# A change to a kernel

A Trainium2 kernel in raw Bass. Each change is traced through the code before it is run; then its result is given, and at the end why.

## The inputs

From the reference program:

~~~python
kernel_name = 'mk_seq_preln_d1_jaxref_r8_251525'
_drawn_inputs = setup_inputs
def setup_inputs(seed: int=0):
    np.random.seed(seed)
    _w = jnp.asarray
    def _L0_attn_setup():
        import jax, jax.numpy as jnp
        import numpy as np
        B, S, IN_DIM, D_MODEL, NUM_HEADS = (4, 256, 128, 128, 16)
        HEAD_DIM = D_MODEL // NUM_HEADS
        CAUSAL = True
        NEG = -9000000000000000.0
        def _xavier(key, shape):
            fan_out, fan_in = shape
            limit = (6.0 / (fan_in + fan_out)) ** 0.5
            return jax.random.uniform(key, shape, jnp.float32, -limit, limit)
        key = jax.random.key(seed)
        ks = jax.random.split(key, 5)
        x = jax.random.normal(ks[0], (B, S, IN_DIM), jnp.float32)
        Wq = _xavier(ks[1], (D_MODEL, IN_DIM))
        Wk = _xavier(ks[2], (D_MODEL, IN_DIM))
        Wv = _xavier(ks[3], (D_MODEL, IN_DIM))
        Wo = _xavier(ks[4], (D_MODEL, D_MODEL))
        bq = jnp.zeros((D_MODEL,), jnp.float32)
        bk = jnp.zeros((D_MODEL,), jnp.float32)
        bv = jnp.zeros((D_MODEL,), jnp.float32)
        bo = jnp.zeros((D_MODEL,), jnp.float32)
        return {'x': x, 'Wq': Wq, 'bq': bq, 'Wk': Wk, 'bk': bk, 'Wv': Wv, 'bv': bv, 'Wo': Wo, 'bo': bo}
    _L0_attn_in = _L0_attn_setup()
    def _L0_ffn_setup():
        import jax, jax.numpy as jnp
        import numpy as np
        B, S, H, I, E = (2, 512, 128, 64, 8)
        key = jax.random.key(seed)
        ks = jax.random.split(key, 5)
        scale_h = 1.0 / np.sqrt(H)
        scale_i = 1.0 / np.sqrt(I)
        return {'hidden_states': jax.random.normal(ks[0], (B, S, H), dtype=jnp.float32), 'gate_w': jax.random.normal(ks[1], (E, H), dtype=jnp.float32) * scale_h, 'w_gate': jax.random.normal(ks[2], (E, I, H), dtype=jnp.float32) * scale_h, 'w_up': jax.random.normal(ks[3], (E, I, H), dtype=jnp.float32) * scale_h, 'w_down': jax.random.normal(ks[4], (E, H, I), dtype=jnp.float32) * scale_i}
    _L0_ffn_in = _L0_ffn_setup()
    _d = {'L0_attn_x': _L0_attn_in['x'], 'L0_attn_Wq': _L0_attn_in['Wq'], 'L0_attn_bq': _L0_attn_in['bq'], 'L0_attn_Wk': _L0_attn_in['Wk'], 'L0_attn_bk': _L0_attn_in['bk'], 'L0_attn_Wv': _L0_attn_in['Wv'], 'L0_attn_bv': _L0_attn_in['bv'], 'L0_attn_Wo': _L0_attn_in['Wo'], 'L0_attn_bo': _L0_attn_in['bo'], 'L0_ffn_gate_w': _L0_ffn_in['gate_w'], 'L0_ffn_w_gate': _L0_ffn_in['w_gate'], 'L0_ffn_w_up': _L0_ffn_in['w_up'], 'L0_ffn_w_down': _L0_ffn_in['w_down']}
    _x0 = _d['L0_attn_x']
    _d['L0_attn_x'] = jax.random.normal(jax.random.fold_in(jax.random.key(seed), 1), (4, 1024, 128), dtype=_x0.dtype)
    del _x0
    return _d
def setup_inputs(seed=0):
    import zlib
    import numpy as np
    out = dict(_drawn_inputs(seed))
    spreads = {'L0_attn_bq': (0.0, 0.1),
     'L0_attn_bk': (0.0, 0.1),
     'L0_attn_bv': (0.0, 0.1),
     'L0_attn_bo': (0.0, 0.1)}
    factors = {}
    for name, (base, spread) in spreads.items():
        noise = np.random.default_rng([zlib.crc32(name.encode()), seed]).standard_normal(out[name].shape)
        drawn = base * np.exp(spread * noise) if base else spread * noise
        out[name] = jnp.asarray(drawn.astype(out[name].dtype))
    for name, factor in factors.items():
        out[name] = (out[name] * factor).astype(out[name].dtype)
    return out
~~~

## The kernel

This version passes the check below. Parts that the changes do not touch are left out, as marked.

~~~python
import concourse.bass as bass
from concourse import mybir
from contextlib import ExitStack
FP32 = mybir.dt.float32
BF16 = mybir.dt.bfloat16
ALU = mybir.AluOpType
ACT = mybir.ActivationFunctionType
AX = mybir.AxisListType
P = 128
BATCH, SEQ, DIM = 4, 1024, 128
HEADS, HD = 16, 8
EXPERTS, INNER = 8, 64
PAIRS = EXPERTS // 2
HALF = 512
TPH = HALF // P
TILES = BATCH * SEQ // P
STEPS = BATCH * SEQ // HALF
GH = 4
UNITS = BATCH * HEADS // GH
UPB = UNITS // BATCH
PART_ROWS = ((0, 3), (3, 2), (5, 1))
ROWS = 6 * HD
ROWS_M = ROWS + 3
INV_COLS = HEADS * SEQ // P
EPS = 1e-5
SCALE = float(HD) ** -0.5
MASKED = -1e30
LOWEST = -3e38
SLOTS = [(c, j, max(0, P * j - HALF * c), HALF - max(0, P * j - HALF * c))
         for c in range(2) for j in range(TPH * (c + 1))]
DIAG = [i for i, (c, j, _, _) in enumerate(SLOTS) if j >= TPH * c]
LAST = {c: max(i for i, s in enumerate(SLOTS) if s[0] == c) for c in range(2)}
LOADS = [(i, rg, s, 1) for i, sl in enumerate(SLOTS) if sl[3] > HALF // 2 for s in range(2) for rg in range(2)]
LOADS += [(i, rg, 0, 2) for i, sl in enumerate(SLOTS) if sl[3] <= HALF // 2 for rg in range(2)]
LOADS.sort(key=lambda l: (l[0], l[2], l[1]))
NL = len(LOADS)
SLOT_LOADS = [[n for n, l in enumerate(LOADS) if l[0] == i] for i in range(len(SLOTS))]
PIECES = []
PIECES.append((P, 0, [(qt, s, P * qt, True) for qt in (0, 4) for s in range(2)]))
PIECES.append((2 * P, 0, [(1, s, 0, True) for s in range(2)]))
PIECES.append((P, 0, [(qt, s, P * qt, True) for qt in (2, 6) for s in range(2)]))
PIECES.append((2 * P, 1, [(2, s, 0, False) for s in range(2)]))
PIECES += [(HALF, 0, [(3, s, 0, True)]) for s in range(2)]
NC0 = len(PIECES)
PIECES.append((2 * P, 0, [(5, s, HALF, True) for s in range(2)]))
PIECES.append((2 * P, 1, [(6, s, HALF, False) for s in range(2)]))
PIECES += [(HALF, 0, [(7, s, HALF, True)]) for s in range(2)]
PIECES += [(HALF, 2, [(qt, s, 0, False)]) for qt in range(4, 8) for s in range(2)]
NP = len(PIECES)
ORDER = "PSSPVSSVaSSPSSPSVSSPVSPSSSPSVSSPSPSVVSPSSPVSPSSVbSSPSPVSSSPVSPSSPSSSPSVS"
LATE = 3
NB = 4
def unit_order(u):
    out = []
    seen = {"S": 0, "V": 0, "P": 0}
    for letter in ORDER:
        n = seen.get(letter, 0)
        seen[letter] = n + 1
        if letter == "S":
            out.append(("load", u, n))
        elif letter == "V":
            if n >= LATE:
                out.append(("values", u, n - LATE))
            elif u:
                out.append(("values", u - 1, len(SLOTS) - LATE + n))
        elif letter == "a":
            out.append(("turn", u, 1))
        elif u + 1 < UNITS:
            out.append(("piece", u + 1, n) if letter == "P" else ("turn", u + 1, 0))
    assert seen["S"] == NL and seen["V"] == len(SLOTS) and seen["P"] == NP
    if u == UNITS - 1:
        out += [("values", u, len(SLOTS) - LATE + n) for n in range(LATE)]
    return out
STAGES = ("xn_t", "q", "k", "v")
def stages(b):
    return [("xn_t", b, 0), ("q", b, 0), ("k", b, 0), ("xn_t", b, 1), ("v", b, 0), ("q", b, 1), ("k", b, 1),
            ("v", b, 1)]
EARLY = stages(1) + stages(2) + stages(3)
LEAD = EARLY[:4]
for n in range(NP):
    LEAD.append(("piece", 0, n))
    if n == NC0 + 2:
        LEAD.append(("turn", 0, 0))
    LEAD += EARLY[4 + n:5 + n] if n < 7 else EARLY[2 * n - 3:2 * n - 1]
ORDERS = [unit_order(u) for u in range(UNITS)]
USES = [e for e in LEAD + [e for o in ORDERS for e in o] if e[0] in ("piece", "turn")]
USE = {e: r for r, e in enumerate(USES)}
def slot_at(u, i):
    return u * len(SLOTS) + i
def load_at(u, n):
    return u * NL + n
def slot_loaded(u, i):
    return load_at(u, SLOT_LOADS[i][-1]) + 1
def diag_at(u, i):
    return u * len(DIAG) + DIAG.index(i) + 1
def layer_kernel(nc, x, wq_t, wk_t, wv_t, wo_t, bq, bk, bv, bo, gate_t, wg_t, wu_t, wd_t, out):
    split = nc.dram_tensor("split_parts", (2, 3, UNITS, HD, GH * SEQ), BF16, kind="Internal").ap()
    inverse = nc.dram_tensor("inverse_sums", (UNITS * GH, SEQ), FP32, kind="Internal").ap()
    sums = nc.dram_tensor("value_sums", (UNITS, GH, HD + 1, SEQ), FP32, kind="Internal").ap()
    x_tiles = x.rearrange("b (n p) f -> p (b n) f", p=P)
    out_tiles = out.rearrange("b (n p) f -> p (b n) f", p=P)
    ctx = ExitStack()
    with ctx:
        def sb(name, shape, dt=FP32):
            return ctx.enter_context(nc.sbuf_tensor(name, shape, dt))
        def sem(name):
            return ctx.enter_context(nc.semaphore(name))
# ... lines 108 to 112 left out
        w_d = sb("w_d", [P, PAIRS, DIM])
        b_qk = sb("b_qk", [P, 2])
        b_v = sb("b_v", [P, 1])
        b_o = sb("b_o", [P, DIM])
        ident = sb("ident", [P, P])
        ident_b = sb("ident_b", [P, P], BF16)
        pick = sb("pick", [P, 2, P], BF16)
        shade = sb("shade", [P, 2, P], BF16)
# ... lines 121 to 123 left out
        x_sb = sb("x_sb", [P, TILES, DIM])
        v_all = sb("v_all", [P, BATCH, SEQ // P, UPB * GH, HD + 1])
        stats = sb("stats", [P, 2, TPH, 6])
        moments = sb("moments", [P, 2, TPH, 2])
# ... lines 128 to 133 left out
        xn_t = sb("xn_t", [P, 2, HALF])
        qk = sb("qk", [P, 3, 2, 2, HALF])
        rest = sb("rest", [P, 2, 2, HALF])
        part = sb("part", [P, 2, 2, 3, HALF], BF16)
        q_rows = sb("q_rows", [P, 3, 2, SEQ], BF16)
        k_rows = sb("k_rows", [P, 3, 2, SEQ], BF16)
        prob = sb("prob", [P, NB, GH, HALF])
        top_p = sb("top_p", [P, 3, SEQ // P, GH])
        top = sb("top", [P, 2, TPH, GH])
        top_rest = sb("top_rest", [P, 2, TPH, GH])
        top_part = sb("top_part", [P, 2, TPH, 2, 3, 2], BF16)
        top_rows = sb("top_rows", [12, 2, HALF], BF16)
        sum_sb = sb("sum_sb", [P, 2, HALF])
        numer, denom = qk[:, 0, 0, :, :], qk[:, 0, 1, :, :]
        attn = rest[:, 0, :, :]
        inv = sb("inv", [P, BATCH, INV_COLS])
# ... lines 150 to 159 left out
        ps = ctx.enter_context(nc.psum_tensor("ps", [P, 8, HALF], FP32))
        BANK_V = 3
        BANK_PROJ, BANK_TURN, BANK_ROUTE, BANK_GATE, BANK_UP, BANK_DOWN = 5, 6, 7, (0, 1), (2, 4), 3
        def pair_banks(r):
            return slice(4 + 2 * (r % 2), 6 + 2 * (r % 2))
        def pair_of(name):
            return [sem(name + "_0"), sem(name + "_1")]
# ... lines 167 to 169 left out
        bias_mm = sem("bias_mm")
        bias_set = sem("bias_set")
        qkv_in = sem("qkv_in")
        x_in = [sem(f"x_in_{n}") for n in range(STEPS)]
# ... lines 174 to 179 left out
        xn_set = pair_of("xn_set")
        turned = pair_of("turned")
        xn_t_set = pair_of("xn_t_set")
        q_mm = pair_of("q_mm")
        k_mm = pair_of("k_mm")
        v_mm = pair_of("v_mm")
        qk_set = pair_of("qk_set")
        part2_set = sem("part2_set")
        part3_set = pair_of("part3_set")
# ... lines 189 to 191 left out
        pool_chain = sem("pool_chain")
        rows_in = [sem(f"rows_in_{k}") for k in range(3)]
        top_in = [[sem(f"top_in_{k}_{c}") for c in range(2)] for k in range(3)]
        load_mm = sem("load_mm")
# ... lines 196 to 222 left out
        xs_set = sem("xs_set")
        xs_turned = sem("xs_turned")
        xs_t_set = sem("xs_t_set")
        gate_mm = sem("gate_mm")
        up_mm = sem("up_mm")
        silu_set = sem("silu_set")
        hidden_set = sem("hidden_set")
        down_mm = sem("down_mm")
        y_set = sem("y_set")
        y_out = pair_of("y_out")
        def hold(eng, s, value):
            if value > 0:
                eng.wait_ge(s, value)
        class Chain:
            def __init__(self, eng, s):
                self.eng, self.s, self.n = eng, s, 0
            def link(self, ins):
                self.n += 1
                ins.then_inc(self.s, 1)
                self.eng.wait_ge(self.s, self.n)
        def load_half(eng, u, rg):
            k = u % 3
            heads = slice(2 * rg * SEQ, (2 * rg + 2) * SEQ)
            for first_row, n in PART_ROWS:
                q_part = {3: 0, 2: 1, 1: 2}[n]
                rows = slice(64 * rg + first_row * HD, 64 * rg + (first_row + n) * HD)
                eng.dma_start(q_rows[rows, k, :, :].rearrange("p s t -> p (s t)"),
                              split[0, q_part:q_part + 1, u, :, heads].to_broadcast((n, HD, 2 * SEQ))
                              ).then_inc(rows_in[k], 16)
                eng.dma_start(k_rows[rows, k, :, :].rearrange("p s t -> p (s t)"),
                              split[1, 0:n, u, :, heads]).then_inc(rows_in[k], 16)
        FRONT = (4, 7, 8)
        block = ctx.enter_context(nc.Block())
        @block.sync
        def _(sp):
            def load_x(n):
                sp.dma_start(x_sb[:, n * TPH:(n + 1) * TPH, :],
                             x_tiles[:, n * TPH:(n + 1) * TPH, :]).then_inc(x_in[n], 16)
            load_x(0)
            load_x(1)
            for dst, src in ((w_qkv[:, 0, :], wq_t), (w_qkv[:, 1, :], wk_t), (w_qkv[:, 2, :], wv_t),
                             (b_qk[:, 0:1], bq), (b_qk[:, 1:2], bk)):
                sp.dma_start(dst, src).then_inc(qkv_in, 16)
            for dst, src in ((b_v[:], bv), (w_o[:], wo_t), (b_o[:], bo.to_broadcast((P, DIM)))):
                sp.dma_start(dst, src).then_inc(bias_in, 16)
            for n in range(2, STEPS):
                load_x(n)
            def send_parts(b, h, units=range(UPB)):
                sp.wait_ge(part3_set[h], b + 1)
                rows = UPB * b + units.start, UPB * b + units.stop
                sp.dma_start(split[:, :, rows[0]:rows[1], :, :]
                             .rearrange("s n u d (g t) -> (u d g) (s n) t", g=GH)
                             [:, :, h * HALF:(h + 1) * HALF],
                             part[32 * units.start:32 * units.stop, h, :, :, :].rearrange("p s n t -> p (s n) t")
                             ).then_inc(split_out[h], 16)
            def load_rows(u):
                for rg in range(2 if u else 1):
                    load_half(sp, u, rg)
            def send_top(u, c):
                k = u % 3
                sp.wait_ge(use_free, USE["turn", u, c] + 1)
                for rg in range(2):
                    sp.dma_start(q_rows[64 * rg + ROWS:64 * rg + ROWS_M, k, :, c * HALF:(c + 1) * HALF],
                                 top_rows[6 * rg:6 * rg + 6, c, :]).then_inc(top_in[k][c], 16)
            def send_sums(u, c):
                sp.wait_ge(sum_set, 2 * u + c + 1)
                for g in range(GH):
                    sp.dma_start(sums[u, g, :, c * HALF:(c + 1) * HALF],
                                 sum_sb[32 * g:32 * g + HD + 1, c, :]).then_inc(sum_out[c], 16)
            for h in range(2):
                send_parts(0, h, range(0, 1))
# ... lines 294 to 303 left out
            for dst, src in ((w_gate[:], gate_t), (w_g[:], wg_t), (w_u[:], wu_t),
                             (w_d[:], wd_t.rearrange("(q r) f -> r q f", q=PAIRS))):
                sp.dma_start(dst, src).then_inc(weights_in, 16)
            def step(u, between=None):
                send_top(u, 1)
                if u:
# ... lines 310 to 325 left out
            def load_sums(b):
                sp.dma_start(inv[:, b, :], sums[b * UPB:(b + 1) * UPB, :, HD, :]
                             .rearrange("u g (c t) -> (u g) c t", t=INV_COLS)).then_inc(sums_in, 16)
            def store_inverse(b):
                sp.dma_start(inverse[b * HEADS:(b + 1) * HEADS, :]
                             .rearrange("h (c t) -> h c t", t=INV_COLS), inv[:, b, :]).then_inc(inv_out, 16)
            def load_attn(b, h):
                tokens = slice(h * HALF, (h + 1) * HALF)
                sp.dma_start(numer[:, h, :], sums[b * UPB:(b + 1) * UPB, :, 0:HD, tokens]
                             .rearrange("u g d t -> (u g) d t")).then_inc(attn_in[h], 16)
                sp.dma_start(denom[:, h, :], inverse[b * HEADS:(b + 1) * HEADS, None, tokens]
                             .to_broadcast((HEADS, HD, HALF))).then_inc(attn_in[h], 16)
            def first_attn():
                sp.wait_ge(inv_out, 16)
                load_attn(0, 0)
                load_attn(0, 1)
                for b in range(1, BATCH - 1):
                    store_inverse(b)
# ... lines 344 to 357 left out
            def store(b, h):
                sp.wait_ge(y_set, b * 2 + h + 1)
                sp.dma_start(out_tiles[:, b * (2 * TPH) + h * TPH:b * (2 * TPH) + (h + 1) * TPH, :],
                             y[:, h, :, :]).then_inc(y_out[h], 16)
            def reload(b):
                for h in range(2):
                    sp.wait_ge(attn_set, b * 2 + h + 1)
                    load_attn(b + 1, h)
                    store(b, h)
# ... lines 367 to 378 left out
        def _(pool):
            chain = Chain(pool, pool_chain)
            g = nc.gpsimd
            chain.link(g.memset(ident[:], 0.0))
            chain.link(g.affine_select(out=ident[:], in_=ident[:], pattern=[[-1, P]], base=0,
                                       channel_multiplier=1, compare_op=ALU.not_equal, fill=1.0))
            g.tensor_copy(ident_b[:], ident[:]).then_inc(const_set, 1)
            g.memset(minus_half[:], -0.5).then_inc(const_set, 1)
            def rsqrt(h, dst_sem):
                chain.link(g.tensor_scalar(spread[:, h, :], moments[:, h, :, 1], EPS, None, ALU.add))
                g.tensor_tensor(rstd[:, h, :], spread[:, h, :], minus_half[:, 0:TPH], ALU.pow).then_inc(dst_sem, 1)
            def rsqrt1(n, steps):
                pool.wait_ge(moments_set, n + steps)
                dst = spread1[:, n:n + steps, :].rearrange("p n i -> p (n i)")
                chain.link(g.tensor_scalar(dst, moments1[:, n:n + steps, :, 1].rearrange("p n i -> p (n i)"),
                                           EPS, None, ALU.add))
                g.tensor_tensor(rstd1[:, n:n + steps, :].rearrange("p n i -> p (n i)"), dst,
                                minus_half[:, 0:steps * TPH], ALU.pow).then_inc(rstd_set, 1)
            pool.wait_ge(const_set, 2)
            rsqrt1(0, 1)
            rsqrt1(1, 1)
            chain.link(g.memset(pick[:], 0.0))
            chain.link(g.memset(shade[:], 0.0))
            for rg in range(2):
                rows = slice(64 * rg, 64 * rg + 64)
                for e in range(2):
                    chain.link(g.affine_select(out=pick[rows, e, :], in_=pick[rows, e, :], pattern=[[-1, P]],
                                               base=64 * e, channel_multiplier=1, compare_op=ALU.not_equal,
                                               fill=1.0))
                    chain.link(g.affine_select(out=shade[rows, e, :], in_=shade[rows, e, :], pattern=[[-1, P]],
                                               base=64 * e, channel_multiplier=1, compare_op=ALU.is_ge,
                                               fill=MASKED))
            g.memset(v_all[:, :, :, :, HD:HD + 1], 1.0).then_inc(v_ones_set, 1)
            rsqrt1(2, 2)
            pool.wait_ge(part2_set, 1)
            g.tensor_tensor(part[:, 0, :, 2, :], rest[:, 0, :, :], part[:, 0, :, 1, :],
                            ALU.subtract).then_inc(part3_set[0], 1)
            for e in range(EXPERTS):
                last = g.memset(ramp[:, :, e:e + 1], float(EXPERTS - e))
            last.then_inc(const_set, 1)
            chain.link(g.memset(shut[:], MASKED))
            chain.link(g.affine_select(out=shut[:], in_=shut[:], pattern=[[1, EXPERTS * INNER]], base=0,
                                       channel_multiplier=-INNER, compare_op=ALU.is_ge, fill=0.0))
            g.affine_select(out=shut[:], in_=shut[:], pattern=[[-1, EXPERTS * INNER]], base=INNER - 1,
# ... lines 423 to 425 left out
            def scale(b):
                pool.wait_ge(rstd_set, b + 2)
                for h in range(2):
                    pool.wait_ge(turned[h], b)
                    for i in range(TPH):
                        n = 2 * b + h
                        last = g.tensor_scalar(xn[:, h, i, :], x_sb[:, n * TPH + i, :], moments1[:, n, i, 0:1],
                                               rstd1[:, n, i:i + 1], ALU.subtract, ALU.mult)
                    last.then_inc(xn_set[h], 1)
            def take_rest(b, h):
                pool.wait_ge(qk_set[h], 2 * b + 2)
                pool.wait_ge(split_out[h], 16 * (b + 1))
                chain.link(g.tensor_copy(part[:, h, :, 0, :], qk[:, b % 3, h, :, :]))
                chain.link(g.tensor_tensor(rest[:, h, :, :], qk[:, b % 3, h, :, :], part[:, h, :, 0, :], ALU.subtract))
            def take_parts(b, h):
                chain.link(g.tensor_copy(part[:, h, :, 1, :], rest[:, h, :, :]))
                g.tensor_tensor(part[:, h, :, 2, :], rest[:, h, :, :], part[:, h, :, 1, :],
                                ALU.subtract).then_inc(part3_set[h], 1)
            scale(2)
            scale(3)
            def split_top(u, c):
                pool.wait_ge(top_set, 2 * u + c + 1)
                if u:
                    pool.wait_ge(use_mm, USE["turn", u - 1, c] + 1)
                src = top[:, c].rearrange("p i (r s) -> p i r s", r=2)
                rest_of = top_rest[:, c].rearrange("p i (r s) -> p i r s", r=2)
                parts = top_part[:, c]
                chain.link(g.tensor_copy(parts[:, :, :, 0, :], src))
                chain.link(g.tensor_tensor(rest_of, src, parts[:, :, :, 0, :], ALU.subtract))
                chain.link(g.tensor_copy(parts[:, :, :, 1, :], rest_of))
                g.tensor_tensor(parts[:, :, :, 2, :], rest_of, parts[:, :, :, 1, :],
                                ALU.subtract).then_inc(top_part_set, 1)
            split_top(0, 0)
            def add_bo(i):
                for j in range(TPH):
                    last = g.tensor_tensor(x_sb[:, i * TPH + j, :], x_sb[:, i * TPH + j, :], b_o[:], ALU.add)
                last.then_inc(bo_added, 1)
            take_rest(1, 0)
            take_parts(1, 0)
            split_top(0, 1)
            pool.wait_ge(bias_set, 1)
            def spare(u):
                b, k = divmod(u, UPB)
# ... lines 469 to 480 left out
                elif u <= UPB * (BATCH - 1):
                    for n in range(2):
                        add_bo(2 * (u - UPB * (BATCH - 2) - 1) + n)
            def step(u, between=None):
                for i in range(len(SLOTS)):
                    if between:
# ... lines 487 to 499 left out
            def weigh(b, h):
                pool.wait_ge(attn_in[h], b * 32 + 32)
                g.tensor_tensor(attn[:, h, :], numer[:, h, :], denom[:, h, :], ALU.mult).then_inc(attn_set, 1)
            def rsqrt3(n, h):
                pool.wait_ge(moments3, n)
                rsqrt(h, rstd3)
            def lead_in(i):
                if i == FRONT[0]:
                    weigh(0, 0)
                    weigh(0, 1)
                    rsqrt3(1, 0)
            for u in range(UNITS - 1):
                step(u)
            step(UNITS - 1, lead_in)
            rsqrt3(2, 1)
            for b in range(BATCH - 1):
                for h in range(2):
                    weigh(b + 1, h)
                    rsqrt3(b * 2 + h + 3, h)
        @block.scalar
        def _(act):
            a = nc.scalar
            act.wait_ge(qkv_in, 16 * 5)
            def made(e, s):
                act.wait_ge(s[e[2]], e[1] + 1)
                return {"xn_t": 0, "q": 1, "k": 2, "v": 3}[e[0]] + (4 * e[2] if e[1] == 0 else 0)
            def copy_xn(b, h):
                bank = made(("xn_t", b, h), turned)
                hold(act, v_mm[h], b)
                a.activation(xn_t[:, h, :], ps[:, bank, :], ACT.Copy).then_inc(xn_t_set[h], 1)
            def copy_side(b, h, side):
                bank = made(("qk"[side], b, h), (q_mm, k_mm)[side])
                if b == 3:
                    act.wait_ge(part3_set[h], 1)
                done = a.activation(qk[:, b % 3, h, side, :], ps[:, bank, :], ACT.Identity, bias=b_qk[:, side:side + 1])
                if b:
                    done.then_inc(qk_set[h], 1)
            def first_part(h):
                for side in range(2):
                    a.activation(part[:, h, side, 0, :], ps[:, 4 * h + 1 + side, :], ACT.Identity,
                                 bias=b_qk[:, side:side + 1]).then_inc(qk_set[h], 1)
            def copy_v(b, h):
                bank = made(("v", b, h), v_mm)
                a.activation(v_all[:, b, h * TPH:(h + 1) * TPH, :, 0:HD],
                             ps[:, bank, :].rearrange("p (j g d) -> p j g d", j=TPH, d=HD),
                             ACT.Copy).then_inc(v_set[h], 1)
            def take(e):
                if e[0] == "xn_t":
                    copy_xn(e[1], e[2])
                elif e[0] in "qk":
                    copy_side(e[1], e[2], "qk".index(e[0]))
                else:
                    copy_v(e[1], e[2])
            for h in range(2):
                copy_xn(0, h)
                copy_side(0, h, 0)
                copy_side(0, h, 1)
                first_part(h)
            copy_v(0, 0)
            copy_v(0, 1)
            for e in EARLY[:4]:
                take(e)
            for h in range(2):
                act.wait_ge(split_out[h], 16)
            act.wait_ge(k_rows_set, 1)
            load_half(act, 0, 1)
            for e in EARLY[4:]:
                take(e)
            def take_sums(u, c):
                act.wait_ge(values_mm, slot_at(u, LAST[c]) + 1)
                hold(act, sum_out[c], 64 * u)
                a.activation(sum_sb[:, c, :], ps[:, BANK_V, :], ACT.Copy).then_inc(sum_set, 1)
            def step(u, between=None):
                for n, (i, rg, s, heads) in enumerate(LOADS):
                    cols = SLOTS[i][3]
                    act.wait_ge(load_mm, load_at(u, n) + 1)
                    if n == SLOT_LOADS[i][0]:
                        hold(act, values_mm, slot_at(u, i) - NB + 1)
                    g0 = 2 * rg + s
                    a.activation(prob[:, i % NB, g0:g0 + heads, 0:cols],
                                 ps[:, load_at(u, n) % 3, 0:heads * cols].rearrange("p (s t) -> p s t", s=heads),
                                 ACT.Exp, scale=SCALE).then_inc(exp_done, 1)
                    if n == SLOT_LOADS[i][-1]:
                        if i == 1 and u:
                            take_sums(u - 1, 1)
                        if i == LAST[0] + 2:
                            take_sums(u, 0)
                        if between:
                            between(i)
            for u in range(UNITS - 1):
                step(u)
            def copy_xn3(n, h):
                act.wait_ge(xn_turned, n)
                a.activation(xn_t[:, h, :], ps[:, BANK_TURN, :], ACT.Copy).then_inc(xn_t3, 1)
            def tanh(n, h):
                act.wait_ge(best_set, n)
                a.activation(weight[:, h, :], best[:, h, :], ACT.Tanh, scale=0.5).then_inc(tanh_set, 1)
            def copy_refused(n):
                act.wait_ge(refused_turned, n)
                a.activation(refused_t[:], ps[0:EXPERTS, BANK_ROUTE, :].bitcast(BF16)[:, HALF:],
                             ACT.Copy).then_inc(refused_t_set, 1)
            def copy_xs(n, h):
                act.wait_ge(xs_turned, n)
                a.activation(xs_t[:, h, :], ps[:, BANK_TURN, :], ACT.Copy).then_inc(xs_t_set, 1)
            def lead_in(i):
                if i == FRONT[1] + 1:
                    copy_xn3(1, 0)
                if i == FRONT[2] + 1:
                    tanh(1, 0)
            step(UNITS - 1, lead_in)
            take_sums(UNITS - 1, 1)
            def back(n4, pr):
                act.wait_ge(gate_mm, n4 + pr + 1)
                hold(act, hidden_set, n4 + pr - 1)
                a.activation(silu[:, pr % 2, :], ps[:, BANK_GATE[pr % 2], :], ACT.Silu).then_inc(silu_set, 1)
# ... lines 615 to 631 left out
        def _(dve):
            chain = Chain(dve, dve_chain)
            v = nc.vector
            def count_moments(src, h, done):
                for i in range(TPH):
                    last = v.bn_stats(stats[:, h, i, :], src(i))
                chain.link(last)
                for i in range(TPH):
                    last = v.bn_aggr(moments[:, h, i, :], stats[:, h, i, :])
                last.then_inc(done, 1)
            def normalise(src, h, done):
                for i in range(TPH):
                    last = v.tensor_scalar(xn[:, h, i, :], src(i), moments[:, h, i, 0:1], rstd[:, h, i:i + 1],
                                           ALU.subtract, ALU.mult)
                last.then_inc(done, 1)
            def x_of(b, h):
                return lambda i: x_sb[:, b * (2 * TPH) + h * TPH + i, :]
            def measure(n):
                dve.wait_ge(x_in[n], 16)
                for i in range(TPH):
                    last = v.bn_stats(stats[:, n % 2, i, :], x_sb[:, n * TPH + i, :])
                chain.link(last)
                for i in range(TPH):
                    last = v.bn_aggr(moments1[:, n, i, :], stats[:, n % 2, i, :])
                last.then_inc(moments_set, 1)
            def scale(b, h):
                hold(dve, turned[h], b)
                dve.wait_ge(rstd_set, h + 1 if b == 0 else 3)
                for i in range(TPH):
                    n = 2 * b + h
                    last = v.tensor_scalar(xn[:, h, i, :], x_sb[:, n * TPH + i, :], moments1[:, n, i, 0:1],
                                           rstd1[:, n, i:i + 1], ALU.subtract, ALU.mult)
                last.then_inc(xn_set[h], 1)
            def take_parts(h):
                dve.wait_ge(qk_set[h], 2)
                chain.link(v.tensor_tensor(rest[:, h, :, :], qk[:, 0, h, :, :], part[:, h, :, 0, :],
                                           ALU.subtract))
                second = v.tensor_copy(part[:, h, :, 1, :], rest[:, h, :, :])
                if h == 0:
                    second.then_inc(part2_set, 1)
                else:
                    chain.link(second)
                    v.tensor_tensor(part[:, h, :, 2, :], rest[:, h, :, :], part[:, h, :, 1, :],
                                    ALU.subtract).then_inc(part3_set[h], 1)
            v.memset(top_p[:], LOWEST).then_inc(top_low_set, 1)
            v.memset(k_rows[:], -1.0).then_inc(k_rows_set, 1)
            measure(0)
            measure(1)
            scale(0, 0)
            dve.wait_ge(bias_in, 16 * 3)
            v.tensor_copy(xs[:, 0, 0, :], b_v[:].to_broadcast((P, DIM))).then_inc(bv_wide_set, 1)
            scale(0, 1)
            dve.wait_ge(bias_mm, 1)
            v.tensor_tensor(b_o[:], b_o[:], ps[:, 7, 0:DIM], ALU.add).then_inc(bias_set, 1)
            measure(2)
            measure(3)
            take_parts(0)
            scale(1, 0)
            scale(1, 1)
            take_parts(1)
            for n in range(4, STEPS):
                measure(n)
            dve.wait_ge(top_low_set, 1)
# ... lines 695 to 707 left out
            def turn(c, r):
                src = ps[0:12, pair_banks(r).start, :].bitcast(BF16)[:, 0:HALF]
                return v.tensor_copy(top_rows[:, c, :], src)
            def join(u, c):
                if u:
                    dve.wait_ge(top_part_set, 2 * (u - 1) + c + 1)
                v.tensor_reduce(top[:, c].rearrange("p i g -> p (i g)"),
                                top_p[:, 0:2 + c, c * TPH:(c + 1) * TPH, :].rearrange("p r i g -> p (i g) r"),
                                AX.X, ALU.max).then_inc(top_set, 1)
            def take(e):
                kind, u, n = e
                r = USE[e]
                if kind == "turn" and u:
                    dve.wait_ge(top_in[(u - 1) % 3][n], 32 * ((u - 1) // 3 + 1))
                if kind == "piece" and n in (0, NC0) and u:
                    dve.wait_ge(top_set, 2 * (u - 1) + 2)
                dve.wait_ge(use_mm, r + 1)
                ins = piece(n, r) if kind == "piece" else turn(n, r)
                ins.then_inc(use_free, 1)
                if kind == "piece" and n in (NC0 - 1, NP - 1):
                    dve.wait_ge(use_free, USE[e] + 1)
                    join(u, 0 if n == NC0 - 1 else 1)
            def invert(b0, b1):
                v.reciprocal(inv[:, b0:b1], inv[:, b0:b1]).then_inc(inv_set, 1)
            for e in LEAD:
                if e[0] in ("piece", "turn"):
                    take(e)
            for u in range(UNITS):
                if u == UNITS - 1:
# ... lines 737 to 739 left out
                for e in ORDERS[u]:
                    if e[0] in ("piece", "turn"):
                        take(e)
            def x1_of(b, h):
                return x_sb[:, b * (2 * TPH) + h * TPH:b * (2 * TPH) + (h + 1) * TPH, :]
            def residual(n, b, h):
                dve.wait_ge(bo_added, n)
                dve.wait_ge(proj_mm, n)
                chain.link(v.tensor_tensor(x1_of(b, h), ps[:, BANK_PROJ, :].rearrange("p (n f) -> p n f", n=TPH),
                                           x1_of(b, h), ALU.add))
                count_moments(x_of(b, h), h, moments3)
                dve.wait_ge(rstd3, n)
                normalise(x_of(b, h), h, xn3)
            def route(n, h):
# ... lines 754 to 756 left out
                dve.wait_ge(best_set, n)
                chain.link(v.tensor_tensor(hit[:, h], logits,
                                           best[:, h, :, None].to_broadcast((P, TPH, EXPERTS)), ALU.is_equal))
                chain.link(v.tensor_tensor(hit[:, h], hit[:, h], ramp[:], ALU.mult))
                chain.link(v.tensor_reduce(first[:, h, :], hit[:, h], AX.X, ALU.max))
                v.tensor_tensor(refused[:, h], hit[:, h],
                                first[:, h, :, None].to_broadcast((P, TPH, EXPERTS)),
                                ALU.not_equal).then_inc(refused_set, 1)
                dve.wait_ge(tanh_set, n)
                chain.link(v.tensor_scalar(weight[:, h, :], weight[:, h, :], 0.5, 0.5, ALU.mult, ALU.add))
                for i in range(TPH):
                    last = v.tensor_scalar(xs[:, h, i, :], xn[:, h, i, :], weight[:, h, i:i + 1], None, ALU.mult)
                last.then_inc(xs_set, 1)
            def back(n4, pr):
                dve.wait_ge(up_mm, n4 + pr + 1)
                dve.wait_ge(silu_set, n4 + pr + 1)
                v.tensor_tensor(hidden[:, pr, :], ps[:, BANK_UP[pr % 2], :], silu[:, pr % 2, :],
                                ALU.mult).then_inc(hidden_set, 1)
            def finish(n, b, h):
                dve.wait_ge(down_mm, n)
                hold(dve, y_out[h], b * 16)
                v.tensor_tensor(y[:, h, :, :], ps[:, BANK_DOWN, :].rearrange("p (n f) -> p n f", n=TPH),
                                x1_of(b, h), ALU.add).then_inc(y_set, 1)
# ... lines 780 to 791 left out
                    route(n + 1, 1 - h)
                back(n4, 2)
                back(n4, 3)
                if n + 2 <= STEPS:
                    residual(n + 2, b + 1, h)
                finish(n, b, h)
        @block.tensor
        def _(pe):
            mm = nc.tensor.matmul
            pe.wait_ge(const_set, 2)
            pe.wait_ge(qkv_in, 16 * 5)
            def turn_tiles(src, bank):
                for i in range(TPH):
                    last = nc.tensor.transpose(ps[:, bank, i * P:(i + 1) * P], src[:, i, :], ident[:])
                return last
            def turn1(b, h, bank):
                pe.wait_ge(xn_set[h], b + 1)
                return turn_tiles(xn[:, h], bank)
            def project(b, h, side, bank):
                pe.wait_ge(xn_t_set[h], b + 1)
                return mm(ps[:, bank, :], w_qkv[:, side, :], xn_t[:, h, :], start=True, stop=True)
            def project_v(b, h, bank):
                pe.wait_ge(xn_t_set[h], b + 1)
                for i in range(TPH):
                    last = mm(ps[:, bank, i * P:(i + 1) * P], xn_t[:, h, i * P:(i + 1) * P],
                              w_qkv[:, 2, :], start=True, stop=True)
                return last
            turn1(0, 0, 0).then_inc(turned[0], 1)
            pe.wait_ge(bv_wide_set, 1)
            mm(ps[:, 7, 0:DIM], xs[:, 0, 0, :], w_o[:], start=True, stop=True).then_inc(bias_mm, 1)
            project(0, 0, 0, 1).then_inc(q_mm[0], 1)
            project(0, 0, 1, 2).then_inc(k_mm[0], 1)
            turn1(0, 1, 4).then_inc(turned[1], 1)
            project(0, 1, 0, 5).then_inc(q_mm[1], 1)
            project(0, 1, 1, 6).then_inc(k_mm[1], 1)
            project_v(0, 0, 3).then_inc(v_mm[0], 1)
            pe.wait_ge(bias_set, 1)
            project_v(0, 1, 7).then_inc(v_mm[1], 1)
            def early(kind, b, h):
                n = 2 * (b - 1) + h
                if kind == "xn_t":
                    pe.wait_ge(xn_t_set[1 - h if n else 0], b if h == 0 else b + 1)
                    turn1(b, h, 0).then_inc(turned[h], 1)
                elif kind == "q":
                    pe.wait_ge(qk_set[1 - h if n else 0], 2 * (b + h) - 1)
                    project(b, h, 0, 1).then_inc(q_mm[h], 1)
                elif kind == "k":
                    pe.wait_ge(qk_set[1 - h if n else 0], 2 * (b + h))
                    project(b, h, 1, 2).then_inc(k_mm[h], 1)
                else:
                    pe.wait_ge(v_set[1 - h if n else 0], b + h)
                    project_v(b, h, 3).then_inc(v_mm[h], 1)
            pe.wait_ge(xn_t_set[1], 1)
            pe.wait_ge(qk_set[1], 2)
            pe.wait_ge(v_set[1], 1)
            pe.wait_ge(v_ones_set, 1)
            def piece(u, n, r):
                width, _, blocks = PIECES[n]
                k = u % 3
                first_bank = pair_banks(r).start
                masked = [blk[3] for blk in blocks]
                for m, (qt, s, k0, _) in enumerate(blocks):
                    for rg in range(2):
                        rows = slice(64 * rg, 64 * rg + ROWS)
                        last = mm(ps[:, first_bank + rg, m * width:(m + 1) * width],
                                  q_rows[rows, k, s, qt * P:(qt + 1) * P],
                                  k_rows[rows, k, s, k0:k0 + width],
                                  start=(m == 0), stop=not masked[0], skip_group_check=True)
                if masked[0]:
                    for e in range(2):
                        for rg in range(2):
                            rows = slice(64 * rg, 64 * rg + 64)
                            dst = (ps[:, first_bank + rg, :].rearrange("p (m t) -> p m t", t=width)
                                   [:, :, width - P + 64 * e:width])
                            last = mm(dst, pick[rows, e, :],
                                      shade[rows, e, None, 64 * e:P].to_broadcast((64, len(blocks), P - 64 * e)),
                                      start=False, stop=True, skip_group_check=True)
                return last
            def turn(c, r):
                bank_b = ps[0:12, pair_banks(r).start, :].bitcast(BF16)
                for i in range(TPH):
                    last = nc.tensor.transpose(bank_b[:, i * P:(i + 1) * P],
                                               top_part[:, c, i].rearrange("p r n s -> p (r n s)"), ident_b[:])
                return last
            def use(e):
                kind, u, n = e
                r = USE[e]
                if kind == "turn":
                    pe.wait_ge(top_part_set, 2 * u + n + 1)
                elif n == 0:
                    pe.wait_ge(rows_in[u % 3], 192 * (u // 3 + 1))
                hold(pe, use_free, r - 1)
                ins = piece(u, n, r) if kind == "piece" else turn(n, r)
                ins.then_inc(use_mm, 1)
            def load(u, n):
                i, rg, s, heads = LOADS[n]
                c, j, q0, cols = SLOTS[i]
                k = u % 3
# ... lines 890 to 893 left out
                rows = slice(64 * rg, 64 * rg + ROWS_M)
                for m in range(heads):
                    last = mm(ps[:, l % 3, m * cols:(m + 1) * cols],
                              k_rows[rows, k, s + m, j * P:(j + 1) * P],
                              q_rows[rows, k, s + m, c * HALF + q0:(c + 1) * HALF],
                              start=True, stop=True)
                last.then_inc(load_mm, 1)
            def values(u, i):
# ... lines 902 to 909 left out
                for g in range(GH):
                    last = mm(ps[32 * g:32 * g + HD + 1, BANK_V, q0:HALF], v_all[:, b, j, first_head + g, :],
                              prob[:, i % NB, g, 0:n], start=(j == 0), stop=(i == LAST[c]))
                last.then_inc(values_mm, 1)
            for e in LEAD:
                if e[0] in ("piece", "turn"):
                    use(e)
                else:
                    early(*e)
            pe.wait_ge(xn_t_set[1], BATCH)
            pe.wait_ge(qk_set[1], 2 * BATCH)
            pe.wait_ge(v_set[1], BATCH)
            def project3(n, h):
                pe.wait_ge(attn_set, n)
                for i in range(TPH):
                    last = mm(ps[:, BANK_PROJ, i * P:(i + 1) * P], attn[:, h, i * P:(i + 1) * P], w_o[:],
                              start=True, stop=True)
                last.then_inc(proj_mm, 1)
            def turn_xn(n, h):
                pe.wait_ge(xn3, n)
                turn_tiles(xn[:, h], BANK_TURN).then_inc(xn_turned, 1)
            def logits(n, h):
                pe.wait_ge(xn_t3, n)
                for i in range(TPH):
                    last = mm(ps[:, BANK_ROUTE, i * EXPERTS:(i + 1) * EXPERTS], xn_t[:, h, i * P:(i + 1) * P],
                              w_gate[:], start=True, stop=True)
                last.then_inc(logit_mm, 1)
            def turn_refused(n, h):
                pe.wait_ge(refused_set, n)
                turned_rows = ps[0:EXPERTS, BANK_ROUTE, :].bitcast(BF16)[:, HALF:]
                for i in range(TPH):
                    last = nc.tensor.transpose(turned_rows[:, i * P:(i + 1) * P], refused[:, h, i, :], ident_b[:])
                last.then_inc(refused_turned, 1)
            def turn_xs(n, h):
                pe.wait_ge(xs_set, n)
                turn_tiles(xs[:, h], BANK_TURN).then_inc(xs_turned, 1)
            def back(n, n4, h, pr):
                if pr == 0:
                    pe.wait_ge(xs_t_set, n)
                    pe.wait_ge(refused_t_set, n)
                cols = slice(pr * P, (pr + 1) * P)
                hold(pe, silu_set, n4 + pr - 1)
                gate = ps[:, BANK_GATE[pr % 2], :]
                mm(gate, w_g[:, cols], xs_t[:, h, :], start=True, stop=False)
                mm(gate, shut[:, cols], refused_t[:], start=False, stop=True).then_inc(gate_mm, 1)
                hold(pe, hidden_set, n4 + pr - 1)
                mm(ps[:, BANK_UP[pr % 2], :], w_u[:, cols], xs_t[:, h, :], start=True, stop=True
                   ).then_inc(up_mm, 1)
            def down(n, n4):
                pe.wait_ge(hidden_set, n4 + PAIRS)
                hold(pe, y_set, n - 1)
                for i in range(TPH):
                    for pr in range(PAIRS):
                        last = mm(ps[:, BANK_DOWN, i * P:(i + 1) * P], hidden[:, pr, i * P:(i + 1) * P],
                                  w_d[:, pr, :], start=(pr == 0), stop=(pr == PAIRS - 1))
                last.then_inc(down_mm, 1)
            def lead_in(i):
                if i == FRONT[0]:
                    pe.wait_ge(const_set, 4)
                    pe.wait_ge(use_free, len(USES))
                    pe.wait_ge(weights_in, 16 * 4)
                    project3(1, 0)
                if i == FRONT[1]:
                    turn_xn(1, 0)
                if i == FRONT[2]:
                    logits(1, 0)
                    project3(2, 1)
# ... lines 977 to 1007 left out
def kernel(L0_attn_x, L0_attn_Wq, L0_attn_bq, L0_attn_Wk, L0_attn_bk, L0_attn_Wv, L0_attn_bv, L0_attn_Wo,
# ... lines 1009 to 1012 left out
    def t(w):
        return np.ascontiguousarray(np.asarray(w).T)
    def by_unit(w):
        return np.ascontiguousarray(w.reshape(-1, HEADS // GH, GH, HD).transpose(0, 1, 3, 2)).reshape(-1, DIM)
    rows = EXPERTS * INNER
    given = {
# ... lines 1019 to 1028 left out
    args = [nc.dram_tensor(n, a.shape, FP32, kind="ExternalInput").ap() for n, a in given.items()]
    out = nc.dram_tensor("out", (BATCH, SEQ, DIM), FP32, kind="ExternalOutput").ap()
# ... lines 1031 to 1034 left out
~~~

## The check

Each version is built for the chip and then run in the instruction-level simulator with its race detector on. The run must end, and the outputs must be finite and agree with the reference within bounds. A version can fail by a data race, a semaphore race, a deadlock, NaN or inf, wrong values, a read of memory that it has not written, or a refusal by the build. The simulator fills memory that was never written with NaN and refuses most reads of bytes that still belong to an earlier tile. The race detector takes semaphore waits and drains, with what follows from them, as order. Queue order serves between TensorE's matmuls and transposes, except in the row-tile case below; on another engine it does not order a compute instruction's write after an earlier compute instruction's read, whatever the distance. It also counts as data races, when nothing orders them, two engines on one PSUM bank and 32-partition quadrant, reads included; two matmuls from different row tiles of one tiling mode into one bank and quadrant; and two Pool instructions in which different Q7 cores both read or both write the same 16 partitions, the cores being counted from each operand's start partition. A wait on an engine's compute instruction covers its earlier compute instructions. Most reads of SBUF or PSUM bytes last written under another tensor's name are refused, padding included.

## Change 1, to the kernel above

~~~diff
--- before.py
+++ after.py
@@ -76,7 +76,7 @@
     return [("xn_t", b, 0), ("q", b, 0), ("k", b, 0), ("xn_t", b, 1), ("v", b, 0), ("q", b, 1), ("k", b, 1),
             ("v", b, 1)]
 EARLY = stages(1) + stages(2) + stages(3)
-LEAD = EARLY[:4]
+LEAD = []
 for n in range(NP):
     LEAD.append(("piece", 0, n))
     if n == NC0 + 2:
@@ -247,10 +247,10 @@
                 q_part = {3: 0, 2: 1, 1: 2}[n]
                 rows = slice(64 * rg + first_row * HD, 64 * rg + (first_row + n) * HD)
                 eng.dma_start(q_rows[rows, k, :, :].rearrange("p s t -> p (s t)"),
-                              split[0, q_part:q_part + 1, u, :, heads].to_broadcast((n, HD, 2 * SEQ))
+                              split[0, q_part, u, :, None, heads].to_broadcast((HD, n, 2 * SEQ))
                               ).then_inc(rows_in[k], 16)
                 eng.dma_start(k_rows[rows, k, :, :].rearrange("p s t -> p (s t)"),
-                              split[1, 0:n, u, :, heads]).then_inc(rows_in[k], 16)
+                              split[1, 0:n, u, :, heads].rearrange("n d t -> d n t")).then_inc(rows_in[k], 16)
         FRONT = (4, 7, 8)
         block = ctx.enter_context(nc.Block())
         @block.sync
@@ -531,13 +531,8 @@
                 bank = made(("qk"[side], b, h), (q_mm, k_mm)[side])
                 if b == 3:
                     act.wait_ge(part3_set[h], 1)
-                done = a.activation(qk[:, b % 3, h, side, :], ps[:, bank, :], ACT.Identity, bias=b_qk[:, side:side + 1])
-                if b:
-                    done.then_inc(qk_set[h], 1)
-            def first_part(h):
-                for side in range(2):
-                    a.activation(part[:, h, side, 0, :], ps[:, 4 * h + 1 + side, :], ACT.Identity,
-                                 bias=b_qk[:, side:side + 1]).then_inc(qk_set[h], 1)
+                a.activation(qk[:, b % 3, h, side, :], ps[:, bank, :], ACT.Identity,
+                             bias=b_qk[:, side:side + 1]).then_inc(qk_set[h], 1)
             def copy_v(b, h):
                 bank = made(("v", b, h), v_mm)
                 a.activation(v_all[:, b, h * TPH:(h + 1) * TPH, :, 0:HD],
@@ -552,13 +547,13 @@
                     copy_v(e[1], e[2])
             for h in range(2):
                 copy_xn(0, h)
+            for h in range(2):
                 copy_side(0, h, 0)
                 copy_side(0, h, 1)
-                first_part(h)
+            for e in EARLY[:4]:
+                take(e)
             copy_v(0, 0)
             copy_v(0, 1)
-            for e in EARLY[:4]:
-                take(e)
             for h in range(2):
                 act.wait_ge(split_out[h], 16)
             act.wait_ge(k_rows_set, 1)
@@ -664,6 +659,7 @@
                 last.then_inc(xn_set[h], 1)
             def take_parts(h):
                 dve.wait_ge(qk_set[h], 2)
+                chain.link(v.tensor_copy(part[:, h, :, 0, :], qk[:, 0, h, :, :]))
                 chain.link(v.tensor_tensor(rest[:, h, :, :], qk[:, 0, h, :, :], part[:, h, :, 0, :],
                                            ALU.subtract))
                 second = v.tensor_copy(part[:, h, :, 1, :], rest[:, h, :, :])
@@ -816,17 +812,16 @@
                     last = mm(ps[:, bank, i * P:(i + 1) * P], xn_t[:, h, i * P:(i + 1) * P],
                               w_qkv[:, 2, :], start=True, stop=True)
                 return last
+            for n in range(48):
+                mm(ps[:, 3, 0:P], ident_b[:], ident_b[:], start=True, stop=True)
             turn1(0, 0, 0).then_inc(turned[0], 1)
             pe.wait_ge(bv_wide_set, 1)
             mm(ps[:, 7, 0:DIM], xs[:, 0, 0, :], w_o[:], start=True, stop=True).then_inc(bias_mm, 1)
+            turn1(0, 1, 4).then_inc(turned[1], 1)
             project(0, 0, 0, 1).then_inc(q_mm[0], 1)
             project(0, 0, 1, 2).then_inc(k_mm[0], 1)
-            turn1(0, 1, 4).then_inc(turned[1], 1)
             project(0, 1, 0, 5).then_inc(q_mm[1], 1)
             project(0, 1, 1, 6).then_inc(k_mm[1], 1)
-            project_v(0, 0, 3).then_inc(v_mm[0], 1)
-            pe.wait_ge(bias_set, 1)
-            project_v(0, 1, 7).then_inc(v_mm[1], 1)
             def early(kind, b, h):
                 n = 2 * (b - 1) + h
                 if kind == "xn_t":
@@ -841,6 +836,11 @@
                 else:
                     pe.wait_ge(v_set[1 - h if n else 0], b + h)
                     project_v(b, h, 3).then_inc(v_mm[h], 1)
+            for e in EARLY[:4]:
+                early(*e)
+            project_v(0, 0, 3).then_inc(v_mm[0], 1)
+            pe.wait_ge(bias_set, 1)
+            project_v(0, 1, 7).then_inc(v_mm[1], 1)
             pe.wait_ge(xn_t_set[1], 1)
             pe.wait_ge(qk_set[1], 2)
             pe.wait_ge(v_set[1], 1)
~~~

### Trace

1. The diff, in order:
   - `LEAD = []` replaces `EARLY[:4]`; this touches the interleave of early stages and pieces, and USE numbers.
   - `load_half`: the source APs of the q and k row loads now put dimension d outermost and the part inside; `q_rows`, `k_rows`, `split`, `rows_in[k]`.
   - `copy_side`: always increments `qk_set[h]`; `first_part` is removed.
   - ACT prologue: both `copy_xn` first, then four `copy_side`, then `EARLY[:4]`, then `copy_v(0, 0)` and `copy_v(0, 1)`.
   - DVE `take_parts`: an added copy of qk into `part[:, h, :, 0, :]`.
   - PE: 48 extra matmuls into bank 3 columns 0:128; `turn1(0, 1, 4)` moved ahead of the projections; `project_v(0, 0, 3)` and `project_v(0, 1, 7)` with their `bias_set` wait moved below a new loop of `early(*e)` over `EARLY[:4]`.

2. LEAD coverage. PIECES has 6 entries up to NC0, then 1 + 1 + 2 + 8 = 12, so NP = 18. For n = 0..6 the slice is `EARLY[4 + n:5 + n]`, entries 4 to 10; n = 7 gives 11 and 12; n = 13 gives `EARLY[23:25]`, which is entry 23 only. Entries 0 to 3 come from the new PE loop and from the ACT loop. All 24 appear once. USES filters only piece and turn entries, so its numbers do not change.

3. Row loads. `split[0, q_part, u, :, None, heads]` is [8, 1, 2048], broadcast to (8, n, 2048). For n = 3, destination row 3d + i receives q part 0 of dimension d. The k source rearranged to "d n t" gives row 3d + i the k part i of dimension d. Both sides use one ordering, and the contraction sums over all 48 rows. For n = 2 and n = 1 the q parts are 1 and 2, with the same ordering. Destination rows 24, 16 and 8 match 8·n. Each half still issues six DMAs, so 12 × 16 = 192 on `rows_in[k]` holds. The mathematics is preserved.

4. Count of `qk_set`. Before, for b = 0, `first_part` added 2 per h; now `copy_side` adds one per side, again 2. `take_parts` waits for `qk_set[h]` at 2, so both sides of `qk[:, 0, h]` are written before the added copy. That copy is linked through `dve_chain`, so the subtraction that follows reads a completed part 0. The Pool read of part 1 and rest still follows `part2_set`. Nothing else writes part 0 of h in that interval: Pool `take_rest(1, 0)` needs `qk_set[0]` at 4 and `split_out[0]` at 32 or less a count of `16 * (b + 1)` = 32. This closes on those waits.

5. The 48 warm-up matmuls. `ident_b` is bf16 [128, 128]; PE waited for `const_set` at 2, met by the `ident_b` copy and the `minus_half` memset, both needed for the count 2, as the third increment comes only after later work including `rsqrt1(2, 2)`. Strictly, Pool's own `pool.wait_ge(const_set, 2)` stands before those. The output is 128 fp32 columns in bank 3, with `start=True` each time. The next user of bank 3 is `project_v(0, 0, 3)` on PE itself with full row tiles, and matmuls complete in program order. No other engine reads bank 3 before `v_mm[0]`. Legal and ordered.

6. The moved `turn1(0, 1, 4)`. It waits for `xn_set[1]` at 1, given by DVE `scale(0, 1)`, which needs `bias_in` at 48 and `rstd_set` at 2. DVE reaches `bias_mm` only after `scale(0, 1)`, and PE issues the bias matmul before this turn. ACT then does `copy_xn(0, 0)` and `copy_xn(0, 1)`: `hold` with value 0 does nothing. Then PE projects into banks 1, 2, 5, 6 and ACT copies each. No cycle so far: `xn_t_set` is 1 and 1, `qk_set` 2 and 2, `v_mm` 0 and 0.

7. The moved value projections, question: does anything in `EARLY[:4]` depend on `v_mm`? EARLY[:4] is (xn_t, 1, 0), (q, 1, 0), (k, 1, 0), (xn_t, 1, 1).
   - PE (xn_t, 1, 0): n = 0, waits for `xn_t_set[0]` at 1, met; `turn1(1, 0, 0)` waits for `xn_set[0]` at 2. DVE `take_parts(0)` needs `qk_set[0]` at 2, met; `scale(1, 0)` needs `turned[0]` at 1 and `rstd_set` at 3, given by Pool `rsqrt1(2, 2)`. So the turn runs and `turned[0]` becomes 2.
   - PE (q, 1, 0): waits for `qk_set[0]` at 1, met, then `project` does `pe.wait_ge(xn_t_set[h], b + 1)`, which is `xn_t_set[0]` at 2.
   - ACT, first entry of `take`: `copy_xn(1, 0)`. `made` waits for `turned[0]` at 2, met. Then `hold(act, v_mm[h], b)` with b = 1 is `wait_ge(v_mm[0], 1)`.

8. Who raises `v_mm[0]`? The printed increments are `project_v(0, 0, 3).then_inc(v_mm[0], 1)` and the "v" branch of `early`. Both lie on PE after the (q, 1, 0) entry of the new loop. PE stands at `xn_t_set[0] >= 2`, which only `copy_xn(1, 0)` can supply; ACT stands before that activation at `v_mm[0] >= 1`. Each waits for the other. In the earlier order `project_v(0, 0, 3)` was issued before any early stage, so the hold was met. The hold exists because `project_v(0, 0)` reads `xn_t[:, 0]`, which `copy_xn(1, 0)` overwrites; the diff leaves it untouched.

9. Can another engine release it? DVE goes on through `scale(1, 0)`, `scale(1, 1)` and `take_parts(1)`; Pool and SP proceed until they need later stages. None of their printed lines increments `v_mm` or `xn_t_set`. Lines left out of the PE body in load, values and later parts come after this point in PE's stream and are not needed for the verdict.

10. A race met before the stall? Bank 0: `turn1(1, 0, 0)` follows the read by `copy_xn(0, 0)` through `xn_t_set[0]`. Banks 1, 2, 5, 6 are not rewritten before the stall. `xn[:, 0]` is rewritten after `turned[0]` at 1. No unordered pair shows.

11. Weighing: the row reordering and the warm-up matmuls hold. The PE and ACT cycle on `xn_t_set[0]` and `v_mm[0]` depends on no timing and is met on every schedule, before any output is stored. The forecast is a deadlock.

Verdict before the run: it deadlocks (chance of passing: 2 in 100).

### Result

The version deadlocked.

~~~text
DeadlockException: Deadlock detected!
simulate(): machine quiescent with 28 timeline(s) still parked — deadlock:
  core 0 I-100: parked on SemWait { wait: SyncWait { sync_type: semaphore, id: 160, ant_name: Some("use_free"), wait_mode: sem_ge_imm, wait_value: Some(10), wait_reg: None }, receive_overhead_ns: 0 }
  core 0 I-1414: parked on SemWait { wait: SyncWait { sync_type: semaphore, id: 130, ant_name: Some("v_mm_0"), wait_mode: sem_ge_imm, wait_value: Some(1), wait_reg: None }, receive_overhead_ns: 8 }
  core 0 I-3329: parked on SemWait { wait: SyncWait { sync_type: semaphore, id: 159, ant_name: Some("use_mm"), wait_mode: sem_ge_imm, wait_value: Some(1), wait_reg: None }, receive_overhead_ns: 7 }
[cut]
~~~

## Trying a fix

Steps 7 and 8 found this fault: `v_mm_0` at 1 is the ACT hold in `copy_xn(1, 0)`. `use_mm` at 1 fits DVE's first `take` and `use_free` at 10 SP's `send_top(0, 0)`, both downstream. PE's own line is cut. `project_v(0, 0, 3)` must precede (q, 1, 0).

~~~diff
--- before.py
+++ after.py
@@ -837,7 +837,7 @@
                     pe.wait_ge(v_set[1 - h if n else 0], b + h)
                     project_v(b, h, 3).then_inc(v_mm[h], 1)
+            project_v(0, 0, 3).then_inc(v_mm[0], 1)
             for e in EARLY[:4]:
                 early(*e)
-            project_v(0, 0, 3).then_inc(v_mm[0], 1)
             pe.wait_ge(bias_set, 1)
             project_v(0, 1, 7).then_inc(v_mm[1], 1)
~~~

`copy_xn(1, 0)` now finds `v_mm[0]` at 1, so PE gets `xn_t_set[0]` at 2. `copy_xn(1, 1)` holds for `v_mm[1]`, but nothing in the PE loop waits on that copy, so PE reaches `project_v(0, 1, 7)`; its `bias_set` needs only `bias_mm`. Bank 3 is read next by `copy_v(0, 0)`, and (v, 1, 0) waits for `v_set[0]`. The reordered row loads, unrun until now, are the remaining risk and look consistent. Chance of passing: 90 in 100.

The patched version passed the check.

The run confirms that moving `project_v(0, 0, 3)` ends the deadlock; the patched version was not run on a chip. The patch cures the cycle. It gives up only that projection's later place; a place just after (xn_t, 1, 0) would serve too. "its `bias_set` needs only `bias_mm`" is false: DVE first waits for `bias_in` at 48 and `rstd_set` at 2. The call of `send_top(0, 0)` rests on left-out lines. "unrun until now" is certain only for the half that ACT loads with `load_half(act, 0, 1)`: if SP was parked in `send_top(0, 0)`, it may already have issued its own half through `load_rows(0)`, whose call is also left out.

## Why change 1 failed

The rule comes from the code's waits: `hold(act, v_mm[h], b)` keeps `xn_t[:, h]` from being overwritten while the value projection reads it, so that projection must be issued before PE waits on the overwriting copy. In the starting kernel both `project_v` calls stood before every early stage. The hold stays in the patched version. A chip would hang too; the Trainium skill's page on debugging hangs names unsatisfiable semaphore waits as a cause.

The trace in hindsight. The forecast before the first run was right, and steps 7 and 8 decided it. Step 1 is loose in saying that `LEAD = []` touches the USE numbers; step 2 corrects it, since USES keeps only piece and turn entries. The recounts hold: 24 early stages, NP = 18, 192 on `rows_in[k]`, `take_rest(1, 0)` needing 4 and 32. Step 9 set left-out PE lines aside because they come later on PE. The patched version keeps the row reordering, the added copy and the 48 warm-up matmuls, and its pass shows no fault in them together in the simulator; none was run alone.

To carry over. When a producing matmul is moved later on one queue, list every wait on its semaphore in the other engines, including holds that protect a buffer from being overwritten, and check that none stands before a signal that the moved-ahead instructions now need.
